# A change to a kernel

A Trainium2 kernel in raw Bass. Each change is traced through the code before it is run; then its result is given, and at the end why.

## The inputs

From the reference program:

~~~python
kernel_name = 'mk_decoder_postln_d1_seqx_r4_9ede7a'
~~~

The reference program's inputs, by name, type and shape:

~~~text
x: float32 [4, 512, 512]
fside_BxS2xS2_0: float32 [4, 512, 512]
ctx_1024: float32 [4, 512, 256]
L0_attn_Wq: float32 [512, 512]
L0_attn_bq: float32 [512]
L0_attn_Wk: float32 [512, 512]
L0_attn_bk: float32 [512]
L0_attn_Wv: float32 [512, 512]
L0_attn_bv: float32 [512]
L0_attn_Wg: float32 [512, 512]
L0_attn_bg: float32 [512]
L0_attn_Wo: float32 [512, 512]
L0_attn_bo: float32 [512]
L0_ffn_gate_w: float32 [8, 512]
L0_ffn_w1: float32 [1408, 512]
L0_ffn_w3: float32 [1408, 512]
L0_ffn_w2: float32 [512, 1408]
L0_ffn_a1: float32 [8, 16, 512]
L0_ffn_b1: float32 [8, 1408, 16]
L0_ffn_a3: float32 [8, 16, 512]
L0_ffn_b3: float32 [8, 1408, 16]
L0_ffn_a2: float32 [8, 16, 1408]
L0_ffn_b2: float32 [8, 512, 16]
~~~

## The kernel

This version passes the check below. Parts that the changes do not touch are left out, as marked.

~~~python
from contextlib import ExitStack
import concourse.bass as bass
from concourse import mybir
F32 = mybir.dt.float32
F32R = mybir.dt.float32r
BF16 = mybir.dt.bfloat16
ALU = mybir.AluOpType
ACT = mybir.ActivationFunctionType
AX = mybir.AxisListType
P = 128
B = 4
T = 512
D = 512
H = 16
DK = D // H
CS = 64
TT = T // P
KT = D // P
GH = P // DK
NG = H // GH
E1 = DK + 1
# ... lines 22 to 29 left out
QT, PQ, PK, PV, AT, PG, OUT = ("qT", "q", "k", "v", "attT", "gate", "out")
MX, MW, RS, SS, XT0, XT1, SW, WT0, WT1 = ("amax_x", "amax_w", "1/s", "s", "xT0", "xT1", "w_scale", "wT0", "wT1")
OX = tuple(f"out{t}" for t in range(TT))
def section(t):
    linear, second = divmod(t, 2)
    half = ((MX, MW), (RS, SS)) if not second else \
        (((XT0, XT1, SW, WT0, WT1), (XT0, SW, WT0))[linear], OX)
    own = [(t, QT), (t + 1, PQ), (t + 1, PK), (t + 1, PV)]
    own += [(linear, item) for item in half[0]]
    own += [(t, AT), (t + 1, PG), (t, OUT)]
    return own + [(linear, item) for item in half[1]]
ORDER = [item for t in range(TT) for item in section(t)]
PER_BANK = len(ORDER) // RING
ATTENTION_ITEMS = (QT, PQ, PK, PV, AT, PG, OUT)
def present(iteration, place):
    t, item = ORDER[place]
    if item not in ATTENTION_ITEMS:
        return 1 <= iteration <= B
    if item in (PQ, PK, PV, PG):
# ... lines 49 to 66 left out
def moments(dve, stats, part, mean, var_eps, wait):
    dve.tensor_tensor(part[:, :, 0:2], stats[:, :, 1:3], stats[:, :, 4:6], ALU.add)
    wait(dve.tensor_tensor(part[:, :, 2], stats[:, :, 1], stats[:, :, 4], ALU.subtract))
    dve.tensor_scalar(mean, part[:, :, 0], 0.5, None, ALU.mult)
    dve.tensor_scalar(part[:, :, 3], part[:, :, 1], 1.0 / D, LN_EPS, ALU.mult, ALU.add)
    wait(dve.scalar_tensor_tensor(part[:, :, 4], part[:, :, 2], 0.25, part[:, :, 2], ALU.mult, ALU.mult))
    return dve.tensor_tensor(var_eps, part[:, :, 3], part[:, :, 4], ALU.add)
def attention_and_experts(nc, xT, x, wT, bias_rows, bias_parts, bias_pick, bo, rope, head_mask, ident_in,
                          w1, w2, x2_dram):
    with ExitStack() as ctx:
        def sb(name, shape, dt=F32):
            return ctx.enter_context(nc.sbuf_tensor(name, shape, dt))
        def sem(name):
            return ctx.enter_context(nc.semaphore(name))
        def sems(name):
            return [sem(name + "1"), sem(name + "2")]
        w_raw = sb("w_raw", [P, KT, D])
        w_hi = sb("w_hi", [P, 5, KT, D], F32R)
        w_lo = sb("w_lo", [P, 5, KT, D], F32R)
# ... lines 86 to 92 left out
        ropes = sb("ropes", [P, 2, TT, DK])
# ... lines 94 to 102 left out
        qk = sb("qk", [P, 2 * D])
        rot_a = sb("rot_a", [P, 2 * D])
        rot_b = sb("rot_b", [P, 2 * D])
        feat = sb("feat", [P, 2 * D])
        v_ext = sb("v_ext", [P, 2, H, E1])
# ... lines 108 to 110 left out
        rden = sb("rden", [P, 2, H])
# ... lines 112 to 119 left out
        rows = sb("rows", [P, 2, D])
        row_max = sb("row_max", [P, 2, TT])
        scale = sb("scale", [P, 2, TT])
        inverse = sb("inverse", [P, 2, TT])
        scaled = [sb("scaled_x", [P, TT, D]), sb("scaled_w", [P, TT, D])]
# ... lines 125 to 130 stand in the diff
        e_part = sb("e_part", [P, TT, 5])
        e_mean = sb("e_mean", [P, TT])
        e_rstd = sb("e_rstd", [P, 3, TT])
        ring = [ctx.enter_context(nc.psum_tensor(f"ring{i}", [P, 512], F32)) for i in range(RING)]
# ... lines 135 to 141 stand in the diff
        bias_ready = sem("bias_ready")
        ones_ready = sem("ones_ready")
        v_ones_ready = sem("v_ones_ready")
        xT_loaded = sems("xT_loaded")
        x_loaded = sem("x_loaded")
# ... lines 147 to 149 left out
        drained = [sem(f"drained{i}") for i in range(RING)]
        rot_a_ready = sem("rot_a_ready")
        rot_b_ready = sem("rot_b_ready")
        rotated = sem("rotated")
        neg_ready = sem("neg_ready")
        exp_ready = sem("exp_ready")
        feat_ready = sem("feat_ready")
# ... lines 157 to 194 left out
        def place(iteration, key):
            n = ORDER.index(key)
            if isinstance(iteration, int):
# ... lines 198 to 201 left out
        def slot(b, t, item):
            if item in (PQ, PK, PV, PG):
                return place(b - 1, (TT, item)) if t == 0 else place(b, (t, item))
            return place(b, (t, item))
        def tile_no(b, t):
            return b * TT + t + 1
        def ahead(b, t, n):
            return b + (t + n) // TT, (t + n) % TT
        def following(b, t):
            return ahead(b, t, 1)
        def exists(b, t):
            return not isinstance(b, int) or tile_no(b, t) <= B * TT
        def has_next(b, t):
            return exists(*following(b, t))
        def has_expert(b):
            return not isinstance(b, int) or b > 0
# ... lines 218 to 222 left out
        def expert_tokens(i, which):
            return (x1, act_in)[which] if i == 0 else w_raw
        block = ctx.enter_context(nc.Block())
        @block.sync
        def _(sp):
            for t in range(2):
# ... lines 229 to 237 stand in the diff
                C = CHANNELS[which]
                if which:
                    sp.wait_ge(scaled_ready[0], 2 * e + 2)
                elif not (isinstance(e, int) and e == 0):
                    sp.wait_ge(scaled_ready[1], 2 * e)
                sp.dma_start(w_raw[:, :, 0:C], (w1, w2)[which][bass.ts(e, D), :]
                             .rearrange("(t p) d -> p t d", p=P)).then_inc(ew_loaded[which], 16)
            def store_x2(e):
                sp.wait_ge(e_normed, (e + 1) * TT)
                sp.dma_start(x2_dram[bass.ts(e, T), :].rearrange("(t p) d -> p t d", p=P),
                             gu[:, :, :]).then_inc(x2_stored, 16)
            def body(b):
# ... lines 250 to 254 left out
                if has_next(b, TT - 1):
                    sp.wait_ge(normed, b * TT + TT)
                    sp.dma_start(x_tok[:, :, :], x[bass.ts(b + 1, T), :]
                                 .rearrange("(t p) d -> p t d", p=P)).then_inc(x_loaded, 16)
            iterations(sp, body)
            load_w(B - 1, 1)
            store_x2(B - 1)
            sp.wait_ge(x2_stored, 16 * B)
        @block.gpsimd
        def _(pool):
            for s in range(2):
                pool.memset(v_ext[:, s, :, DK:E1], 1.0).then_inc(v_ones_ready, 1)
            pool.wait_ge(consts_loaded, CONSTS)
            def split(b, t):
                pool.wait_ge(xhi_ready, tile_no(b, t))
# ... lines 270 to 290 stand in the diff
                pool.tensor_tensor(x_tok[:, t, :], x_tok[:, t, :], bo_bc[:, :], ALU.add).then_inc(xres_ready, 1)
            def diagonals(e, which):
                kc = CHANNELS[which] // P
                pool.wait_ge(s_ready[which], e + 1)
                if isinstance(e, int) and e == 0:
                    pool.wait_ge(consts_loaded, CONSTS)
                for i in range(2):
                    pool.tensor_tensor(diag[:, i, 0:kc, :],
                                       ident[:, :].unsqueeze(1).to_broadcast([P, kc, P]),
                                       small[:, 3 - i, 0:kc].unsqueeze(2).to_broadcast([P, kc, P]),
                                       ALU.mult).then_inc(diag_ready[which], 1)
            def scale_channels(e, which):
                C = CHANNELS[which]
                for i, item in enumerate((RS, SS)):
                    k, _, done, _ = place(e + 1, (which, item))
                    if (which, i) == (0, 0) and not (isinstance(e, int) and e == 0):
                        pool.wait_ge(x2_stored, 16 * e)
                    pool.wait_ge(drained[k], done)
                    pool.tensor_tensor(scaled[i][:, :, 0:C], expert_tokens(i, which)[:, :, 0:C],
                                       rows[:, i, 0:C].unsqueeze(1).to_broadcast([P, TT, C]),
                                       ALU.mult).then_inc(scaled_ready[which], 1)
            def scales_diagonal(e, which):
                pool.wait_ge(scale_ready[which], 2 * e + 2)
                pool.tensor_tensor(diag[:, 0, :, :],
                                   ident[:, :].unsqueeze(1).to_broadcast([P, KT, P]),
                                   scale[:, 1, :].unsqueeze(2).to_broadcast([P, KT, P]),
                                   ALU.mult).then_inc(sw_diag_ready[which], 1)
            def expert_residual(e):
# ... lines 319 to 321 left out
                pool.tensor_tensor(gu[:, :, :], gu[:, :, :], x1[:, :, :], ALU.add).then_inc(summed, 1)
# ... lines 323 to 325 left out
            def body(b):
                for t in range(TT):
# ... lines 328 to 331 left out
                    if has_next(b, t):
                        rotate(*following(b, t))
# ... lines 334 to 347 left out
        def _(act):
            for dst, src in ((bias_part[:, :], bias_parts), (att[:, :], bias_rows),
                             (gate[:, :], bias_pick), (ident[:, :], ident_in), (mask[:, :], head_mask),
                             (ropes[:, :, :, :], rope), (bo_bc[:, :], bo)):
                act.dma_start(dst, src).then_inc(consts_loaded, 16)
            def x_hi(b, t):
                act.wait_ge(xT_loaded[t % 2], 16 * (b * 2 + t // 2 + 1))
                if not (isinstance(b, int) and tile_no(b, t) <= 2):
                    k, _, done, _ = slot(*ahead(b, t, -2), PG)
                    act.wait_ge(filled[k], done)
                act.activation(xT_hi[:, t % 2, :, :], xT_raw[:, t % 2, :, :], ACT.Copy).then_inc(xhi_ready, 1)
            def load_xT(b, t):
                act.wait_ge(xlo_ready, tile_no(b, t) - 2)
                act.dma_start(xT_raw[:, t % 2, :, :], xT[:, bass.ds(b * T + t * P, P)]
                              .rearrange("(k p) t -> p k t", p=P)).then_inc(xT_loaded[t % 2], 16)
# ... lines 363 to 377 stand in the diff
                k, _, done, step = slot(b, t, PV)
                act.wait_ge(filled[k], done)
                act.wait_ge(s_updated, 2 * (tile_no(b, t) - 1))
                if t < 2:
                    act.wait_ge(v_ones_ready, 2)
                act.activation(v_ext[:, t % 2, :, 0:DK], ring[k][:, :].rearrange("p (h e) -> p h e", e=DK),
                               ACT.Copy).then_inc(drained[k], step)
            def gate_out(b, t):
                k, _, done, step = slot(b, t, PG)
                act.wait_ge(filled[k], done)
                if isinstance(b, int) and b == 0 and t == 0:
                    act.wait_ge(bias_ready, 2)
# ... lines 390 to 397 stand in the diff
                act.wait_ge(num_ready, 2 * (tile_no(b, t) - 1))
                act.activation(q_T[:, :, :], ring[k][:, :].rearrange("p (g t) -> p g t", g=NG), ACT.Copy)\
                    .then_inc(drained[k], step)
            def attT_hi(b, t):
                k, _, done, _ = slot(b, t, AT)
                act.wait_ge(filled[k], done)
                if not (isinstance(b, int) and tile_no(b, t) == 1):
                    before = ahead(b, t, -1)
                    k_out, _, done, _ = slot(*before, OUT)
                    act.wait_ge(filled[k_out], done)
                act.activation(att_hi[:, :, :], ring[k][:, :].rearrange("p (g t) -> p g t", g=KT), ACT.Copy)\
# ... lines 409 to 413 left out
            def channel_rows(e, which):
                C = CHANNELS[which]
                for i, item in enumerate((RS, SS)):
                    k, _, done, step = place(e + 1, (which, item))
                    act.wait_ge(filled[k], done)
                    act.activation(rows[:, i, 0:C], ring[k][:, 0:C], ACT.Copy).then_inc(drained[k], step)
            def quantised(e, which, i):
                C = CHANNELS[which]
                act.wait_ge(clamped[which], 2 * e + i + 1)
                act.activation(q[i][:, :, 0:C], scaled[i][:, :, 0:C], ACT.Copy, bias=-ROUND)\
                    .then_inc(q_ready[which], 1)
            def transposed_out(e, which, i):
                for j in range(CHANNELS[which] // P // 2):
                    k, _, done, step = place(e + 1, (which, ((XT0, XT1), (WT0, WT1))[i][j]))
                    act.wait_ge(filled[k], done)
                    act.activation(qT[i][:, 2 * j:2 * j + 2, :],
                                   ring[k][:, :].bitcast(BF16).rearrange("p (c t) -> p c t", c=2),
                                   ACT.Copy).then_inc(drained[k], step)
            def scales_row(e, which):
                k, _, done, step = place(e + 1, (which, SW))
                act.wait_ge(filled[k], done)
                act.activation(rows[:, 0, :], ring[k][:, :], ACT.Copy).then_inc(drained[k], step)
# ... lines 436 to 443 left out
                scales_row(e, which)
                transposed_out(e, which, 1)
            def expert_deviation(e):
                act.wait_ge(e_var_ready, e + 1)
                act.activation(e_rstd[:, 1, :], e_rstd[:, 0, :], ACT.Sqrt).then_inc(e_std_ready, 1)
# ... lines 449 to 459 stand in the diff
                    expert, more = has_expert(b), has_next(b, t)
                    qT_out(b, t)
                    if more:
                        qk_out(*following(b, t), PQ)
                    if expert and t == 2:
                        silu(b - 1)
                    if more:
                        qk_out(*following(b, t), PK)
                        v_out(*following(b, t))
# ... lines 469 to 471 left out
                    if more:
                        gate_out(*following(b, t))
                        exponential(*following(b, t))
# ... lines 475 to 493 left out
        def _(dve):
# ... lines 495 to 502 left out
            dve.tensor_tensor(att[:, :], att[:, :], hi.bitcast(F32), ALU.subtract).then_inc(bias_hi_ready, 1)
            dve.tensor_scalar(feat[:, 0:D], hi.bitcast(F32), bias_part[:, 0:1], None, ALU.mult)\
                .then_inc(bias_hi_ready, 1)
            dve.wait_ge(bias_hi_ready, 3)
            dve.scalar_tensor_tensor(bias_hl[:, :], att[:, :], bias_part[:, 1:2], feat[:, 0:D],
# ... lines 508 to 525 stand in the diff
                dve.wait_ge(num_ready, 2 * (tile_no(b, t) - 1))
                dve.tensor_tensor(s_bd[:, c, :, :].rearrange("p (a g) n -> p a g n", a=2),
                                  s_ps[:, :, 0:2 * GE].rearrange("p a (g n) -> p a g n", g=2),
                                  mask[:, :].unsqueeze(1).unsqueeze(1).to_broadcast([P, 2, 2, GE]),
                                  ALU.mult).then_inc(s_masked, 1)
            def attend(b, t):
                dve.wait_ge(num_ready, 2 * tile_no(b, t))
                n4 = n_ps[:, :, 0:2 * GE].rearrange("p a (h e) -> p a h e", e=E1)
                dve.tensor_scalar(rden[:, 0, :].rearrange("p (a h) -> p a h", a=2), n4[:, :, :, DK],
                                  DEN_EPS, 2.0, ALU.add, ALU.mult).then_inc(den_ready, 1)
                k, _, done, _ = slot(b, t, PG)
                dve.wait_ge(drained[k], done)
                if not (isinstance(b, int) and tile_no(b, t) == 1):
                    before = ahead(b, t, -1)
                    k, _, done, _ = slot(*before, AT)
                    dve.wait_ge(filled[k], done)
                for a in range(2):
                    half = bass.ts(a, D // 2)
                    dve.scalar_tensor_tensor(att[:, half].rearrange("p (h e) -> p h e", e=DK),
                                             gate[:, half].rearrange("p (h e) -> p h e", e=DK), 1.0,
                                             n4[:, a, :, 0:DK], ALU.add, ALU.mult).then_inc(gated, 1)
                dve.wait_ge(den_ready, tile_no(b, t))
                dve.reciprocal(rden[:, 1, :], rden[:, 0, :]).then_inc(rden_ready, 1)
                dve.wait_ge(rden_ready, tile_no(b, t))
                dve.wait_ge(gated, 2 * tile_no(b, t))
                att3 = att[:, :].rearrange("p (h e) -> p h e", e=DK)
                dve.tensor_tensor(att3, att3, rden[:, 1, :].unsqueeze(2).to_broadcast([P, H, DK]), ALU.mult)\
                    .then_inc(att_ready, 1)
            def attT_lo(b, t):
                k, _, _, step = slot(b, t, AT)
                dve.wait_ge(att_hi_ready, tile_no(b, t))
                dve.tensor_tensor(att_lo[:, :, :], ring[k][:, :].rearrange("p (g t) -> p g t", g=KT),
                                  att_hi[:, :, :].bitcast(F32), ALU.subtract).then_inc(drained[k], step)
            def add_residual(b, t):
                k, _, done, step = slot(b, t, OUT)
                dve.wait_ge(filled[k], done)
                dve.wait_ge(xres_ready, tile_no(b, t))
                dve.tensor_tensor(x_tok[:, t, :], ring[k][:, :], x_tok[:, t, :], ALU.add).then_inc(drained[k], step)
# ... lines 564 to 576 left out
            def normalise(b):
# ... lines 578 to 582 left out
                for t in range(TT):
                    dve.tensor_scalar(x1[:, t, :], x_tok[:, t, :], mean[:, t:t + 1], rstd[:, 2, t:t + 1],
                                      ALU.subtract, ALU.mult).then_inc(normed, 1)
# ... lines 586 to 596 left out
            def channel_ratio(e, which):
                C, kc = CHANNELS[which], CHANNELS[which] // P
                link = linked(e, which, 0)
                for i, item in enumerate((MX, MW)):
                    k, _, done, step = place(e + 1, (which, item))
# ... lines 602 to 607 left out
                dve.tensor_tensor(small[:, 1, 0:kc], amax[:, 0, 0:kc], small[:, 0, 0:kc], ALU.mult)\
# ... lines 609 to 615 left out
            def quantise(e, which, i):
                C = CHANNELS[which]
                out = scaled[i]
# ... lines 619 to 622 left out
                dve.tensor_scalar(scale[:, i, :], row_max[:, i, :], Q_EPS, 1.0 / QMAX, ALU.max, ALU.mult)\
# ... lines 624 to 626 left out
                for t in range(TT):
                    dve.tensor_scalar(out[:, t, 0:C], out[:, t, 0:C], inverse[:, i, t:t + 1], ROUND,
                                      ALU.mult, ALU.add).then_inc(shifted[which], 1)
# ... lines 630 to 632 left out
            def linear_out(e, which):
                k, _, done, _ = place(e + 1, (which, SW))
                dve.wait_ge(drained[k], done)
                for t in range(TT):
                    k, _, done, step = place(e + 1, (which, OX[t]))
                    dve.wait_ge(filled[k], done)
                    dve.scalar_tensor_tensor(gu[:, t, :], ring[k][:, :], scale[:, 0, t:t + 1], rows[:, 0, :],
                                             ALU.mult, ALU.mult).then_inc(drained[k], step)
            def activated(e):
                dve.wait_ge(silu_ready, e + 1)
                dve.tensor_tensor(act_in[:, :, :], sl[:, :, 0:D // 2], gu[:, :, D // 2:D], ALU.mult)\
# ... lines 644 to 651 left out
                    .then_inc(e_var_ready, 1)
            def expert_normalise(e):
                dve.wait_ge(e_std_ready, e + 1)
                dve.reciprocal(e_rstd[:, 2, :], e_rstd[:, 1, :]).then_inc(e_rstd_ready, 1)
                dve.wait_ge(e_rstd_ready, e + 1)
# ... lines 657 to 664 stand in the diff
                for t in range(TT):
                    which, second = divmod(t, 2)
                    if expert and not second:
                        if which:
                            activated(b - 1)
                        channel_top(b - 1, which, 0)
                    elif expert:
                        quantise(b - 1, which, 0)
                    mask_state(b, t, 1)
                    if expert and not second:
                        channel_top(b - 1, which, 1)
# ... lines 676 to 689 stand in the diff
                        linear_out(b - 1, which)
                    if has_next(b, t):
                        mask_state(*following(b, t), 0)
                variance(b)
                if expert:
# ... lines 695 to 713 left out
        def _(pe):
            def project(b, t, item):
                k, free, _, step = slot(b, t, item)
                i = (PQ, PK, PV, PG).index(item)
                if item == PQ:
                    pe.wait_ge(xlo_ready, tile_no(b, t))
                pe.wait_ge(drained[k], free)
                pe.matmul(ring[k][:, :], pick[:, i, :], bias_hl[:, :], start=True, stop=False)
                for c in range(KT):
                    last = matmul_split(pe, ring[k][:, :], xT_hi[:, t % 2, c, :], xT_lo[:, t % 2, c, :],
                                        w_hi[:, i, c, :], w_lo[:, i, c, :], False, c == KT - 1)
# ... lines 725 to 731 stand in the diff
                last.then_inc(filled[k], step)
            def update_state(b, t, c):
# ... lines 734 to 739 stand in the diff
                    first = t == 0 and c == 0 and g % 2 == 0
                    last = pe.matmul(s_ps[:, g // 2, (g % 2) * GE:(g % 2 + 1) * GE],
                                     feat[rows_c, D + g * P:D + (g + 1) * P],
                                     v_ext[rows_c, t % 2, g * GH:(g + 1) * GH, :].rearrange("p h e -> p (h e)"),
                                     start=first, stop=True, skip_group_check=True)
                last.then_inc(s_updated, 1)
            def numerators(b, t, c):
                pe.wait_ge(s_masked, 2 * (tile_no(b, t) - 1) + c + 1)
                if c == 0:
                    k, _, done, _ = slot(b, t, QT)
                    pe.wait_ge(drained[k], done)
                    pe.wait_ge(gated, 2 * (tile_no(b, t) - 1))
                    pe.wait_ge(den_ready, tile_no(b, t) - 1)
# ... lines 753 to 757 left out
            def att_transposed(b, t):
                k, free, _, step = slot(b, t, AT)
                pe.wait_ge(att_ready, tile_no(b, t))
                pe.wait_ge(drained[k], free)
                for g in range(NG):
                    last = pe.transpose(ring[k][:, bass.ts(g, P)], att[:, bass.ts(g, P)], ident[:, :])
                last.then_inc(filled[k], step)
            def output(b, t):
                k, free, _, step = slot(b, t, OUT)
                k_at, _, done, _ = slot(b, t, AT)
                pe.wait_ge(drained[k_at], done)
                pe.wait_ge(drained[k], free)
                for c in range(KT):
                    last = matmul_split(pe, ring[k][:, :], att_hi[:, c, :], att_lo[:, c, :],
                                        w_hi[:, 4, c, :], w_lo[:, 4, c, :], c == 0, c == KT - 1)
                last.then_inc(filled[k], step)
            def maxima(e, which):
                for i, item in enumerate((MX, MW)):
                    k, free, _, step = place(e + 1, (which, item))
                    pe.wait_ge(top_ready[which], 2 * e + i + 1)
                    pe.wait_ge(drained[k], free)
                    for c in range(CHANNELS[which] // P):
                        last = pe.transpose(ring[k][:, bass.ts(c, P)], top[:, i, bass.ts(c, P)], ident[:, :])
                    last.then_inc(filled[k], step)
            def channel_rows(e, which):
                C = CHANNELS[which]
                for i, item in enumerate((RS, SS)):
                    k, free, _, step = place(e + 1, (which, item))
# ... lines 786 to 789 left out
            def transposed(e, which, i):
                pe.wait_ge(q_ready[which], 2 * e + i + 1)
                for j in range(CHANNELS[which] // P // 2):
                    k, free, _, step = place(e + 1, (which, ((XT0, XT1), (WT0, WT1))[i][j]))
                    pe.wait_ge(drained[k], free)
                    half = ring[k][:, :].bitcast(BF16).rearrange("p (c t m) -> p c t m", c=2, t=TT)
                    for c in range(2):
                        for t in range(TT):
                            last = pe.transpose(half[:, c, t, :], q[i][:, t, bass.ts(2 * j + c, P)],
# ... lines 799 to 808 left out
            def linear(e, which):
# ... lines 810 to 814 left out
                for t in range(TT):
                    k, free, _, step = place(e + 1, (which, OX[t]))
                    pe.wait_ge(drained[k], free)
                    for c in range(kc):
                        last = pe.matmul(ring[k][:, :], qT[0][:, c, bass.ts(t, P)], qT[1][:, c, :],
# ... lines 820 to 825 left out
            for i, item in enumerate((PQ, PK, PV, PG)):
                pe.wait_ge(w_lo_ready, i + 1)
                project(0, 0, item)
            pe.wait_ge(w_lo_ready, 5)
            def body(b):
                for t in range(TT):
                    which, second = divmod(t, 2)
                    expert, more = has_expert(b), has_next(b, t)
                    q_transposed(b, t)
                    update_state(b, t, 0)
                    if more:
                        project(*following(b, t), PQ)
                    numerators(b, t, 0)
                    update_state(b, t, 1)
                    if more:
                        project(*following(b, t), PK)
                    numerators(b, t, 1)
                    if more:
                        project(*following(b, t), PV)
# ... lines 845 to 847 left out
                    if more:
                        project(*following(b, t), PG)
# ... lines 850 to 864 left out
UP = 2 * D + 2 * P
DOWN = P + D
RAW = 3
FAR = -3.0e38
XC0, U0, UM0, MT, WB0, PREPARED = 0, 4, 8, 12, 13, 15
def mixture(nc, x2_dram, a13g, stream, b2T, ident_in, descending, out_dram):
    with ExitStack() as ctx:
        def sb(name, shape, dt=F32):
            return ctx.enter_context(nc.sbuf_tensor("f_" + name, shape, dt))
        def sem(name):
            return ctx.enter_context(nc.semaphore("f_" + name))
# ... lines 876 to 886 left out
        w_raw = sb("w_raw", [P, RAW, UP + DOWN])
# ... lines 888 to 933 left out
        drained = [sem(f"drained{i}") for i in range(2)]
# ... lines 935 to 939 left out
        exp_ready = sem("exp_ready")
# ... lines 941 to 961 left out
        def slot(b, n):
            return n % 2, b * ((PREPARED + 1 - n % 2) // 2) + n // 2
# ... lines 964 to 974 left out
        def _(sp):
            for dst, src in ((ident[:, :], ident_in), (desc[:, :], descending),
                             (a_raw[:, :, :], a13g.rearrange("(k p) n -> p k n", p=P)), (b2_raw[:, :], b2T)):
                sp.dma_start(dst, src).then_inc(consts_loaded, 16)
            def load_x2(b):
                sp.dma_start(x2[:, :, :], x2_dram[bass.ts(b, T), :].rearrange("(t p) d -> p t d", p=P))\
                    .then_inc(x2_loaded, 16)
            def load_x3(b):
                sp.dma_start(x3[:, :, :], x2_dram[bass.ts(b, T), :].rearrange("(t p) d -> p t d", p=P))\
                    .then_inc(x3_loaded, 16)
            def store(b):
                sp.wait_ge(normed, b * TT + TT)
                sp.dma_start(out_dram[bass.ts(b, T), :].rearrange("(t p) d -> p t d", p=P), x3[:, :, :])\
# ... lines 988 to 990 left out
            with sp.Fori(0, B - 1) as b:
                for n in (XC0 + KT - 2, XC0 + KT - 1):
                    k, before = slot(b, n)
                    sp.wait_ge(filled[k], before + 1)
                load_x2(b + 1)
                store(b)
                sp.wait_ge(out_stored, 16 * b + 16)
                load_x3(b + 1)
            store(B - 1)
            sp.wait_ge(out_stored, 16 * B)
        @block.gpsimd
        def _(pool):
            def gate(b, f, choice):
# ... lines 1004 to 1006 left out
                pool.tensor_tensor(gated[:, choice, :], silu[:, choice, :], weightT[:, choice, :], ALU.mult)\
                    .then_inc(gated_ready, 1)
            def total(b, f):
                pool.wait_ge(act_ready, 2 * tiles(b, f))
                pool.wait_ge(act_lo_ready, 2 * (tiles(b, f) - 1))
                pool.tensor_tensor(act[:, 2, :], act[:, 0, :], act[:, 1, :], ALU.add).then_inc(sum_ready, 1)
            def split_up(b, f):
                pool.wait_ge(up_hi_ready, tiles(b, f))
                pool.tensor_tensor(up_lo[:, f % 2, :], w_raw[:, f % RAW, 0:UP], up_hi[:, f % 2, :].bitcast(F32),
                                   ALU.subtract).then_inc(up_lo_ready, 1)
            def split_down(b, f):
                pool.wait_ge(down_hi_ready, tiles(b, f))
                pool.tensor_tensor(down_lo[:, f % 3, :], w_raw[:, f % RAW, UP:UP + DOWN],
                                   down_hi[:, f % 3, :].bitcast(F32), ALU.subtract).then_inc(down_lo_ready, 1)
            def prepare(b):
# ... lines 1022 to 1025 left out
                for k in range(2):
                    kk, n = slot(b, WB0 + k)
# ... lines 1028 to 1036 left out
            def close(b, following):
                if following:
                    following(b + 1)
            batches(pool, prepare, hidden, close)
        @block.scalar
        def _(sc):
            def fetch(b, f):
# ... lines 1044 to 1046 left out
                sc.dma_start(w_raw[:, f % RAW, :], stream[f, :, :]).then_inc(streamed[f % RAW], 16)
            PER = [len(range(r, FT, RAW)) for r in range(RAW)]
            def split_up(b, f):
# ... lines 1050 to 1052 left out
                sc.activation(up_hi[:, f % 2, :], w_raw[:, r, 0:UP], ACT.Copy).then_inc(up_hi_ready, 1)
            def split_down(b, f):
                r = f % RAW
                sc.wait_ge(z_done, tiles(b, f - 3) if f >= 3 else b * FT)
                sc.activation(down_hi[:, f % 3, :], w_raw[:, r, UP:UP + DOWN], ACT.Copy).then_inc(down_hi_ready, 1)
            sc.wait_ge(consts_loaded, 64)
            sc.activation(a_hi[:, :, :], a_raw[:, :, :], ACT.Copy).then_inc(consts_ready, 1)
            sc.activation(b2_hi[:, :], b2_raw[:, :], ACT.Copy).then_inc(consts_ready, 1)
            def x_hi(b):
                for c in range(KT):
                    k, n = slot(b, XC0 + c)
                    sc.wait_ge(filled[k], n + 1)
                    sc.activation(xT_hi[:, c, :], h_ps[k][:, :], ACT.Copy).then_inc(xT_hi_ready, 1)
# ... lines 1066 to 1070 left out
            def softmax_exp(b):
                sc.wait_ge(gap_ready, b + 1)
                sc.activation(soft[:, 1, :], soft[:, 0, :], ACT.Exp).then_inc(exp_ready, 1)
            def masked_out(b):
                for a in range(4):
                    k, n = slot(b, UM0 + a)
                    sc.wait_ge(filled[k], n + 1)
                    sc.activation(umT_hi[:, a, :], h_ps[k][:, :], ACT.Copy).then_inc(um_hi_ready, 1)
                k, n = slot(b, MT)
                sc.wait_ge(filled[k], n + 1)
                sc.wait_ge(z_masked, 2 * b)
                sc.activation(maskT[:, :, :], h_ps[k][:, :].bitcast(BF16).rearrange("p (a t) -> p a t", a=2),
                              ACT.Copy).then_inc(drained[k], 1)
                for a in range(2):
                    k, n = slot(b, WB0 + a)
                    sc.wait_ge(filled[k], n + 1)
                    sc.activation(weightT[:, a, :], h_ps[k][:, :], ACT.Copy).then_inc(drained[k], 1)
            def z_split(b):
                sc.wait_ge(z_summed, b + 1)
                sc.activation(z_hi[:, :], zm[:, 2, :], ACT.Copy).then_inc(z_hi_ready, 1)
# ... lines 1091 to 1100 left out
            def hidden(b):
                for f in range(FT):
# ... lines 1103 to 1111 left out
                    sc.activation(act_hi[:, 0, :], act[:, 1, :], ACT.Copy).then_inc(act_hi_ready, 1)
                    sc.wait_ge(sum_ready, tiles(b, f))
                    sc.activation(act_hi[:, 1, :], act[:, 2, :], ACT.Copy).then_inc(act_hi_ready, 1)
# ... lines 1115 to 1117 left out
            def close(b, following):
                if following:
# ... lines 1120 to 1125 left out
                if following:
# ... lines 1127 to 1130 left out
        def _(dve):
# ... lines 1132 to 1145 left out
            def x_lo(b):
                for c in range(KT):
                    k, n = slot(b, XC0 + c)
# ... lines 1149 to 1151 left out
            def choose(b):
                link = waiter(step_done, b * 13)
                for t in range(TT):
                    k, n = slot(b, U0 + t)
                    dve.wait_ge(filled[k], n + 1)
                    dve.tensor_copy(ax[:, t, :], h_ps[k][:, 0:NU]).then_inc(drained[k], 1)
                k, n = slot(b, U0 + TT - 1)
# ... lines 1159 to 1179 left out
            def mask(b):
# ... lines 1181 to 1187 left out
                for a in range(2):
                    dve.tensor_copy(masks[:, a, :, :, :],
                                    coef[:, a, :, :].unsqueeze(3).to_broadcast([P, TT, E, R])).then_inc(masks_ready, 1)
                dve.wait_ge(exp_ready, b + 1)
                dve.tensor_scalar(soft[:, 2, :], soft[:, 1, :], 1.0, None, ALU.add).then_inc(weight_ready, 1)
# ... lines 1193 to 1195 left out
                dve.tensor_tensor(weight[:, 1, :], soft[:, 1, :], weight[:, 0, :], ALU.mult).then_inc(weight_ready, 1)
# ... lines 1197 to 1221 left out
            def mask_z(b):
# ... lines 1223 to 1227 left out
                dve.tensor_tensor(zm[:, 2, :], zm[:, 0, :], zm[:, 1, :], ALU.add).then_inc(z_summed, 1)
# ... lines 1229 to 1232 left out
            def normalise(b):
                dve.wait_ge(x3_loaded, 16 * b + 16)
                for t in range(TT):
                    dve.wait_ge(y_ready, b * TT + t + 1)
                    dve.tensor_tensor(x3[:, t, :], y_ps[t][:, :], x3[:, t, :], ALU.add).then_inc(y_added, 1)
# ... lines 1238 to 1244 left out
                for t in range(TT):
                    dve.tensor_scalar(x3[:, t, :], x3[:, t, :], mean[:, t:t + 1], rstd[:, 2, t:t + 1],
                                      ALU.subtract, ALU.mult).then_inc(normed, 1)
# ... lines 1248 to 1258 left out
        def _(pe):
# ... lines 1260 to 1327 left out
            def masked_transposed(b):
# ... lines 1329 to 1338 left out
                half = h_ps[k][:, :].bitcast(BF16).rearrange("p (a t m) -> p a t m", a=2, t=TT)
# ... lines 1340 to 1390 left out
def host_arrays(inputs):
# ... lines 1392 to 1396 left out
    sin, cos = np.sin(ang), np.cos(ang)
# ... lines 1398 to 1420 left out
    return dict(
# ... lines 1422 to 1426 left out
        wT=np.stack([inputs[f"L0_attn_W{c}"].T for c in "qkvgo"]),
# ... lines 1428 to 1443 left out
~~~

## The check

Each version is built for the chip and then run in the instruction-level simulator with its race detector on. The run must end, and the outputs must be finite and agree with the reference within bounds. A version can fail by a data race, a semaphore race, a deadlock, NaN or inf, wrong values, a read of memory that it has not written, or a refusal by the build. The simulator fills memory that was never written with NaN and refuses most reads of bytes that still belong to an earlier tile.

## Change 1, to the kernel above

~~~diff
--- before.py
+++ after.py
@@ -125,6 +125,7 @@
         q = [sb("qx", [P, TT, D], BF16), sb("qw", [P, TT, D], BF16)]
         qT = [sb("qxT", [P, KT, T], BF16), sb("qwT", [P, KT, D], BF16)]
         gu = scaled[0]
+        staging = [w_raw, scaled[0], scaled[1]]
         sl = scaled[1]
         act_in = sb("act_in", [P, TT, D // 2])
         e_stats = stats
@@ -135,7 +136,7 @@
         s_ps = ctx.enter_context(nc.psum_tensor("s_ps", [P, 2, 512], F32))
         n_ps = ctx.enter_context(nc.psum_tensor("n_ps", [P, 2, 512], F32))
         consts_loaded = sem("consts_loaded")
-        w_loaded = sem("w_loaded")
+        w_loaded = [sem(f"w_loaded{i}") for i in range(5)]
         w_hi_ready = sem("w_hi_ready")
         w_lo_ready = sem("w_lo_ready")
         bias_hi_ready = sem("bias_hi_ready")
@@ -229,9 +230,10 @@
                 sp.dma_start(xT_raw[:, t, :, :], xT[:, bass.ts(t, P)]
                              .rearrange("(k p) t -> p k t", p=P)).then_inc(xT_loaded[t], 16)
             for i in range(5):
-                if i:
-                    sp.wait_ge(w_lo_ready, i)
-                sp.dma_start(w_raw[:, :, :], wT[i].rearrange("(k p) n -> p k n", p=P)).then_inc(w_loaded, 16)
+                if i >= 3:
+                    sp.wait_ge(w_lo_ready, i - 2)
+                sp.dma_start(staging[i % 3][:, :, :], wT[i].rearrange("(k p) n -> p k n", p=P))\
+                    .then_inc(w_loaded[i], 16)
             sp.dma_start(x_tok[:, :, :], x[0:T, :].rearrange("(t p) d -> p t d", p=P)).then_inc(x_loaded, 16)
             sp.wait_ge(w_lo_ready, 5)
             def load_w(e, which):
@@ -270,21 +272,23 @@
                 pool.tensor_tensor(xT_lo[:, t % 2, :, :], xT_raw[:, t % 2, :, :],
                                    xT_hi[:, t % 2, :, :].bitcast(F32), ALU.subtract).then_inc(xlo_ready, 1)
             def rotate(b, t):
-                for item in (PQ, PK):
+                sin = ropes[:, 1, t, :].rearrange("p (i two) -> p i two", two=2)
+                for i, item in enumerate((PQ, PK)):
                     k, _, done, _ = slot(b, t, item)
                     pool.wait_ge(drained[k], done)
-                pool.wait_ge(feat_ready, tile_no(b, t) - 1)
-                q4 = qk[:, :].rearrange("p (h i two) -> p h i two", i=DK // 2, two=2)
-                b4 = rot_b[:, :].rearrange("p (h i two) -> p h i two", i=DK // 2, two=2)
-                cos = ropes[:, 0, t, :].unsqueeze(1).to_broadcast([P, 2 * H, DK])
-                sin = ropes[:, 1, t, :].rearrange("p (i two) -> p i two", two=2)
-                pool.tensor_tensor(rot_a[:, :].rearrange("p (h i) -> p h i", i=DK),
-                                   qk[:, :].rearrange("p (h i) -> p h i", i=DK), cos, ALU.mult)\
-                    .then_inc(rot_a_ready, 1)
-                for two in range(2):
-                    pool.tensor_tensor(b4[:, :, :, two], q4[:, :, :, 1 - two],
-                                       sin[:, :, two].unsqueeze(1).to_broadcast([P, 2 * H, DK // 2]),
-                                       ALU.mult).then_inc(rot_b_ready, 1)
+                    if not (isinstance(b, int) and tile_no(b, t) == 1):
+                        pool.wait_ge(feat_ready, 2 * (tile_no(b, t) - 1) - 1 + i)
+                    q4 = qk[:, bass.ts(i, D)].rearrange("p (h i two) -> p h i two", i=DK // 2, two=2)
+                    b4 = rot_b[:, bass.ts(i, D)].rearrange("p (h i two) -> p h i two", i=DK // 2, two=2)
+                    for two in range(2):
+                        pool.tensor_tensor(b4[:, :, :, two], q4[:, :, :, 1 - two],
+                                           sin[:, :, two].unsqueeze(1).to_broadcast([P, H, DK // 2]),
+                                           ALU.mult).then_inc(rot_b_ready, 1)
+                    if i == 0:
+                        pool.tensor_tensor(rot_a[:, 0:D].rearrange("p (h i) -> p h i", i=DK),
+                                           qk[:, 0:D].rearrange("p (h i) -> p h i", i=DK),
+                                           ropes[:, 0, t, :].unsqueeze(1).to_broadcast([P, H, DK]), ALU.mult)\
+                            .then_inc(rot_a_ready, 1)
             def residual(b, t):
                 if t == 0:
                     pool.wait_ge(x_loaded, b * 16 + 16)
@@ -363,15 +367,15 @@
             for t in range(2):
                 x_hi(0, t)
             load_xT(0, 2)
-            for i in range(5):
-                act.wait_ge(w_loaded, 16 * (i + 1))
-                act.activation(w_hi[:, i, :, :], w_raw[:, :, :], ACT.Copy).then_inc(w_hi_ready, 1)
+            def weight_hi(i):
+                act.wait_ge(w_loaded[i], 16)
+                act.activation(w_hi[:, i, :, :], staging[i % 3][:, :, :], ACT.Copy).then_inc(w_hi_ready, 1)
             def qk_out(b, t, item):
                 k, _, done, step = slot(b, t, item)
                 act.wait_ge(filled[k], done)
-                if item == PQ:
-                    act.wait_ge(rot_a_ready, tile_no(b, t) - 1)
-                    act.wait_ge(rot_b_ready, 2 * (tile_no(b, t) - 1))
+                if not (isinstance(b, int) and tile_no(b, t) == 1):
+                    act.wait_ge(rot_b_ready, 4 * (tile_no(b, t) - 1) - (2 if item == PQ else 0))
+                    act.wait_ge(rot_a_ready, 2 * (tile_no(b, t) - 1) - (1 if item == PQ else 0))
                 act.activation(qk[:, bass.ts((PQ, PK).index(item), D)], ring[k][:, :], ACT.Copy)\
                     .then_inc(drained[k], step)
             def v_out(b, t):
@@ -390,8 +394,10 @@
                 act.wait_ge(gated, 2 * (tile_no(b, t) - 1))
                 act.activation(gate[:, :], ring[k][:, :], ACT.Tanh, scale=0.5).then_inc(drained[k], step)
             def exponential(b, t):
-                act.wait_ge(neg_ready, tile_no(b, t))
-                act.activation(rot_b[:, :], rot_b[:, :], ACT.Exp).then_inc(exp_ready, 1)
+                for i in range(2):
+                    act.wait_ge(neg_ready, 2 * (tile_no(b, t) - 1) + i + 1)
+                    half = bass.ts(i, D)
+                    act.activation(rot_b[:, half], rot_b[:, half], ACT.Exp).then_inc(exp_ready, 1)
             def qT_out(b, t):
                 k, _, done, step = slot(b, t, QT)
                 act.wait_ge(filled[k], done)
@@ -449,11 +455,15 @@
             def deviation(b):
                 act.wait_ge(var_ready, b + 1)
                 act.activation(rstd[:, 1, :], rstd[:, 0, :], ACT.Sqrt).then_inc(std_ready, 1)
+            for i in range(3):
+                weight_hi(i)
             qk_out(0, 0, PQ)
             qk_out(0, 0, PK)
+            weight_hi(3)
             v_out(0, 0)
+            weight_hi(4)
+            exponential(0, 0)
             gate_out(0, 0)
-            exponential(0, 0)
             def body(b):
                 for t in range(TT):
                     which, second = divmod(t, 2)
@@ -508,18 +518,28 @@
                                      ALU.mult, ALU.add).then_inc(bias_ready, 1)
             for i in range(5):
                 dve.wait_ge(w_hi_ready, i + 1)
-                dve.tensor_tensor(w_lo[:, i, :, :], w_raw[:, :, :], w_hi[:, i, :, :].bitcast(F32),
+                dve.tensor_tensor(w_lo[:, i, :, :], staging[i % 3][:, :, :], w_hi[:, i, :, :].bitcast(F32),
                                   ALU.subtract).then_inc(w_lo_ready, 1)
-            def rotated_sum(b, t):
-                dve.wait_ge(rot_a_ready, tile_no(b, t))
-                dve.wait_ge(rot_b_ready, 2 * tile_no(b, t))
-                dve.tensor_tensor(rot_a[:, :], rot_a[:, :], rot_b[:, :], ALU.add).then_inc(rotated, 1)
-                dve.wait_ge(rotated, tile_no(b, t))
-                dve.tensor_scalar(rot_b[:, :], rot_a[:, :], 0.0, None, ALU.min).then_inc(neg_ready, 1)
-            def features(b, t):
-                dve.wait_ge(exp_ready, tile_no(b, t))
+            def rotated_sum(b, t, i):
+                half = bass.ts(i, D)
+                n = 2 * (tile_no(b, t) - 1) + i + 1
+                dve.wait_ge(rot_b_ready, 2 * n)
+                if i:
+                    k, _, done, _ = slot(b, t, PK)
+                    dve.wait_ge(drained[k], done)
+                    dve.tensor_tensor(rot_a[:, half].rearrange("p (h i) -> p h i", i=DK),
+                                      qk[:, half].rearrange("p (h i) -> p h i", i=DK),
+                                      ropes[:, 0, t, :].unsqueeze(1).to_broadcast([P, H, DK]), ALU.mult)\
+                        .then_inc(rot_a_ready, 1)
+                dve.wait_ge(rot_a_ready, n)
+                dve.tensor_tensor(rot_a[:, half], rot_a[:, half], rot_b[:, half], ALU.add).then_inc(rotated, 1)
+                dve.wait_ge(rotated, n)
+                dve.tensor_scalar(rot_b[:, half], rot_a[:, half], 0.0, None, ALU.min).then_inc(neg_ready, 1)
+            def features(b, t, i):
+                half = bass.ts(i, D)
+                dve.wait_ge(exp_ready, 2 * (tile_no(b, t) - 1) + i + 1)
                 dve.wait_ge(s_updated, 2 * (tile_no(b, t) - 1))
-                dve.scalar_tensor_tensor(feat[:, :], rot_a[:, :], 0.0, rot_b[:, :], ALU.max, ALU.add)\
+                dve.scalar_tensor_tensor(feat[:, half], rot_a[:, half], 0.0, rot_b[:, half], ALU.max, ALU.add)\
                     .then_inc(feat_ready, 1)
             def mask_state(b, t, c):
                 dve.wait_ge(s_updated, 2 * (tile_no(b, t) - 1) + c + 1)
@@ -657,8 +677,10 @@
                 for t in range(TT):
                     dve.tensor_scalar(gu[:, t, :], gu[:, t, :], e_mean[:, t:t + 1], e_rstd[:, 2, t:t + 1],
                                       ALU.subtract, ALU.mult).then_inc(e_normed, 1)
-            rotated_sum(0, 0)
-            features(0, 0)
+            for i in range(2):
+                rotated_sum(0, 0, i)
+            for i in range(2):
+                features(0, 0, i)
             mask_state(0, 0, 0)
             def body(b):
                 expert = has_expert(b)
@@ -676,14 +698,17 @@
                     elif expert:
                         quantise(b - 1, which, 1)
                     attend(b, t)
+                    if has_next(b, t):
+                        rotated_sum(*following(b, t), 0)
                     attT_lo(b, t)
                     if has_next(b, t):
-                        rotated_sum(*following(b, t))
+                        rotated_sum(*following(b, t), 1)
                     if expert and not second:
                         channel_ratio(b - 1, which)
                     add_residual(b, t)
                     if has_next(b, t):
-                        features(*following(b, t))
+                        features(*following(b, t), 0)
+                        features(*following(b, t), 1)
                     if expert and not second:
                         channel_scale(b - 1, which)
                     elif expert:
@@ -725,7 +750,7 @@
                 last.then_inc(filled[k], step)
             def q_transposed(b, t):
                 k, free, _, step = slot(b, t, QT)
-                pe.wait_ge(feat_ready, tile_no(b, t))
+                pe.wait_ge(feat_ready, 2 * tile_no(b, t) - 1)
                 pe.wait_ge(drained[k], free)
                 for g in range(NG):
                     last = pe.transpose(ring[k][:, bass.ts(g, P)], feat[:, bass.ts(g, P)], ident[:, :])
@@ -734,6 +759,7 @@
                 if c == 0:
                     k, _, done, _ = slot(b, t, PV)
                     pe.wait_ge(drained[k], done)
+                    pe.wait_ge(feat_ready, 2 * tile_no(b, t))
                 pe.wait_ge(s_masked, 2 * (tile_no(b, t) - 1) + c)
                 rows_c = slice(c * CS, (c + 1) * CS)
                 for g in range(NG):
~~~

### Trace

1. The diff in order:
   - `staging = [w_raw, scaled[0], scaled[1]]` is a new alias list.
   - `w_loaded` becomes five semaphores.
   - SP loads weight i into `staging[i % 3]`, waiting only for i >= 3.
   - Pool `rotate` works on halves of `qk` and `rot_b`. It writes only half 0 of `rot_a`.
   - ACT gets `weight_hi(i)`, new counts in `qk_out`, and a halved `exponential`.
   - The ACT prologue is reordered.
   - DVE `w_lo` reads `staging`. `rotated_sum` and `features` take a half, and DVE computes half 1 of `rot_a`.
   - The DVE prologue and body orders change.
   - PE `q_transposed` waits for `2 * tile_no - 1`, and `update_state` waits for `2 * tile_no`.

2. Staging shapes and slots. `w_raw` is [P, KT, D], and `scaled` is [P, TT, D]. KT = TT = 4, both are F32, and no space is added. Weights 0 to 4 use slots 0, 1, 2, 0, 1. Weight 3 waits for `w_lo_ready` 1. `w_lo` 0 itself waited for `w_hi_ready` 1, so both readers of slot 0 are finished. Weight 4 waits for 2, which closes slot 1 likewise. Each DMA has its own semaphore and one increment of 16, so completions out of order cannot satisfy the wrong wait. The Trainium skill's DMA page asks for one semaphore per in-flight slot, and this has it.

3. Does anyone write `scaled` or `w_raw` while a weight is still staged? `load_w` follows `sp.wait_ge(w_lo_ready, 5)`. The Pool write in `scale_channels(0, 0)` waits for `drained[k]` of RS. ACT gives that after a PE fill, which depends on Pool `diagonals` and its wait on `s_ready`, from the channel work that DVE does in iteration 1. That comes after the whole `w_lo` loop. Slots 1 and 2 are free by then.

4. Does the prologue form a cycle?
   - ACT runs `weight_hi` 0, 1, 2, then `qk_out` PQ and PK. PE needs `w_lo_ready` 1 and 2 for those; DVE needs only `w_hi_ready` 1 and 2.
   - `weight_hi(3)` needs DMA 3, which needs `w_lo_ready` 1.
   - `v_out` needs PV, and so `w_lo_ready` 3, already obtainable. It also needs the ones memset, the first Pool work.
   - `weight_hi(4)` needs DMA 4, which needs `w_lo_ready` 2. DVE then reaches 5 and enters `rotated_sum(0, 0, 0)`.
   - `exponential(0, 0)` needs `neg_ready` 1 and 2. These come from DVE and from Pool's rotation of PQ and PK, both already drained.
   - `gate_out` needs PG filled, and PE needs `w_lo_ready` 4 for it. The PV bank, if shared, was drained by `v_out`.
   
   No arrow points backwards. Pool's prologue lines are left out, but the x load behind them now needs only `w_lo_ready` 2.

5. `rot_b_ready` counts. Each half adds 2 and each tile 4. For tile 1, DVE has n = 1 and waits for 2, then n = 2 and waits for 4. For tile 7, n = 13 gives 26 (24 + 2) and n = 14 gives 28. For tile 16, n = 31 and 32 give 62 and 64. ACT writing tile N waits for `4 * (N - 1) - 2` on PQ and `4 * (N - 1)` on PK. For tile 2 these are 2 and 4: exactly the `rot_b` reads of each half of tile 1's `qk`.

6. `rot_a_ready` now has two incrementing engines. Can a count be reached by the wrong increment? For tile M, Pool makes increment 2M - 1 and DVE makes 2M. In `rotated_sum(M, 0)` DVE waits for 2M - 1 before it can issue its own increment 2M. For tile M + 1, half 0, Pool waits for `feat_ready` at 2M - 1, which is `features(M, 0)`. DVE issues that after `rotated_sum(M, 1)`, inside which it waited for `rot_a_ready` 2M. The body and the prologue both put the sums first. The increments therefore alternate in a forced order: 1 Pool, 2 DVE, 3 Pool, 4 DVE, up to 32. ACT's waits for 1 and 2 at tile 2, and 29 and 30 at tile 16, each name a single increment.

7. Who still reads `qk`, `rot_a` and `rot_b` when they are overwritten?
   - `qk` half 1 is read by Pool twice and by DVE once. ACT waits for both semaphores before PK. Half 0 is covered by `rot_a_ready` 2M - 1 and `rot_b_ready` 4M - 2.
   - Pool's write of half 0 waits for `feat_ready` 2M - 1, after `features(M, 0)`, which itself waited for the exponential of half 0. Half 1 waits for 2M.
   - DVE's write of `rot_a` half 1 follows `rot_b_ready`, behind Pool's wait on `feat_ready` 2M. The earlier read has completed.

8. Reads after writes on DVE. The Trainium skill's VectorE page warns that program order does not protect such a read. DVE's product into `rot_a` half 1 is followed by `wait_ge(rot_a_ready, n)` with n = 2N. The sum is followed by `wait_ge(rotated, n)`, and `rotated` rises once per half. The minimum reaches ACT through `neg_ready` 2(N - 1) + i + 1. `features` waits for the matching `exp_ready`. The DVE read of `qk` half 1 has its own `drained[k]` wait for PK. `ropes` is ordered through Pool's `consts_loaded` wait and then `rot_b_ready`.

9. `feat`. `q_transposed` reads `feat` columns g * P for NG = 4, that is 0 to 511, half 0 alone; `feat_ready` 2N - 1 covers it. `update_state` reads from D onward and waits for 2N at c = 0; c = 1 follows on PE. Both halves are overwritten only after `s_updated` 2(N - 1), and the previous tile's transposes precede those matmuls on PE, whose matmuls complete in program order by the TensorE page.

10. Steady-state deadlock. `rotated_sum(next, 0)` now precedes `attT_lo`. It needs PQ of the next tile: PE projects it after `update_state(b, t, 0)`, and ACT drains it before the attention transpose. PSUM has 8 banks; `s_ps` and `n_ps` take 4, so the ring has at most 4. If it is 4, PQ's predecessor in its bank is four places back, in the previous section, drained earlier. Pool makes half 0 of both products before waiting for PK. Its lines ahead of `rotate` are left out; nothing printed makes them wait for `attT_lo`. ACT's `exponential(next)` comes after `gate_out(next)`, and DVE reaches `features` later. No cycle appears.

11. Operands. Each half views as [P, 16, 32], and the rope row broadcasts to [P, H, DK]. The strided form is [P, 16, 16]. All are SBUF, legal for Pool and DVE. Four more semaphores are small against the 256 on the core, of which some are reserved. At tile 1 the guards skip the waits that would be negative; elsewhere the values are positive.

12. The riskiest new access is DVE's share of `rot_a` and of `rot_a_ready`. The waits on `rot_a_ready` n and on Pool's `feat_ready` close it. The second risk, weights staged in the `scaled` buffers, closes through `w_lo_ready` and the DVE order. No fault is found in the printed lines; the forecast is a pass, with the omitted Pool and loop lines as the remaining doubt.

Verdict before the run: it passes the check (chance of passing: 87 in 100).

### Result

The version passed the check.

## Why change 1 passed

A near version deadlocked:

~~~text
DeadlockException: Deadlock detected!
simulate(): machine quiescent with 9 timeline(s) still parked — deadlock:
  Core 0: DVE waits for PL, PL waits for DVE.
  The program has branches, so an instruction said to be still to come may never run.
  Core 0: DVE is stuck at I-1080 (EventSemaphore, just before kernel.py:529): rot_b_ready (Sem126) is 2 and must be >= 4. PL I-144 (TensorTensor, kernel.py:283) would add 1, but PL is stuck at it; 45 more instructions would add to it.
[cut]
~~~

From that version to this one:

~~~diff
--- before.py
+++ after.py
@@ -277,5 +277,6 @@
                     k, _, done, _ = slot(b, t, item)
                     pool.wait_ge(drained[k], done)
-                    pool.wait_ge(feat_ready, 2 * (tile_no(b, t) - 1) + i)
+                    if not (isinstance(b, int) and tile_no(b, t) == 1):
+                        pool.wait_ge(feat_ready, 2 * (tile_no(b, t) - 1) - 1 + i)
                     q4 = qk[:, bass.ts(i, D)].rearrange("p (h i two) -> p h i two", i=DK // 2, two=2)
                     b4 = rot_b[:, bass.ts(i, D)].rearrange("p (h i two) -> p h i two", i=DK // 2, two=2)
~~~

The place most easily broken is Pool's wait before it writes a half of `rot_b`. It may name the previous tile's `features` but none of this tile's, because DVE issues both `rotated_sum` halves of a tile before either `features` half. The passing line waits for `2 * (tile_no(b, t) - 1) - 1 + i`: for tile 2 that is 1, then 2, both increments of tile 1. The guard skips tile 1.

The near version waited for `2 * (tile_no(b, t) - 1) + i`. At tile 1 the second half needs `feat_ready` 1, which `features(0, 0, 0)` gives. DVE reaches it only after `rotated_sum(0, 0, 1)`, whose `dve.wait_ge(rot_b_ready, 2 * n)` has n = 2 and needs 4. Pool has made only the two increments of half 0.

The message shows this: `rot_b_ready` is 2 and must be >= 4, and PL I-144, a TensorTensor that would add 1, is stuck. The message does not print the semaphore that I-144 waits for; the only line that differs is Pool's wait on `feat_ready`, and changing it removed the deadlock, so it is `feat_ready`. The rule comes from the code: a wait may not need an increment that the other engine issues only after a wait for work that stands behind this wait.

On a chip. No chip run of this version is shown, and a pass in the simulator leaves that open.

The trace in hindsight. The forecast was right. Step 7 matched Pool's two waits to the previous tile's `features` halves, and step 6 fixed the order of sums before features. Step 11 noted the guards at tile 1. Together these hold the facts that close the near version's cycle, but no step put them together as a Pool and DVE deadlock test: step 4 gave Pool's rotation at tile 1 only as following the drains, and step 12 ranked the shared `rot_a_ready` first.



Steps 3, 4 and 10 partly rested on left-out lines; step 10 also assumed a ring of 4 banks. The pass settles for the simulator the doubts about the omitted Pool lines and a cycle in the loop.

To carry over. When a per-tile wait that guards an overwrite of the previous tile's data is split into halves, compute each half's wait at the first tile and check that its increment belongs to the previous tile. Then check that the incrementing engine does not reach that increment only after a wait for output that the waiting engine issues behind this same wait.
